# A change to a kernel

A Trainium2 kernel in raw Bass. Each change is traced through the code before it is run; then its result is given, and at the end why.

## The inputs

From the reference program:

~~~python
kernel_name = 'mk_dlrm_tower_d1_rec_r8_e086f3'
~~~

The reference program's inputs, by name, type and shape:

~~~text
dense_ctx: float32 [512, 16]
ids: int32 [512, 39]
tbl_0: float32 [125000, 16]
tbl_1: float32 [12500, 16]
tbl_2: float32 [12500, 16]
tbl_3: float32 [12500, 16]
tbl_4: float32 [1000, 16]
tbl_5: float32 [12500, 16]
tbl_6: float32 [1000, 16]
tbl_7: float32 [12500, 16]
tbl_8: float32 [125000, 16]
tbl_9: float32 [1250, 16]
tbl_10: float32 [1000, 16]
tbl_11: float32 [12500, 16]
tbl_12: float32 [1250, 16]
tbl_13: float32 [1250, 16]
tbl_14: float32 [1250, 16]
tbl_15: float32 [125000, 16]
tbl_16: float32 [1250, 16]
tbl_17: float32 [1250, 16]
tbl_18: float32 [1000, 16]
tbl_19: float32 [1250, 16]
tbl_20: float32 [1000, 16]
tbl_21: float32 [12500, 16]
tbl_22: float32 [12500, 16]
tbl_23: float32 [1250, 16]
tbl_24: float32 [1000, 16]
tbl_25: float32 [1250, 16]
tbl_26: float32 [12500, 16]
tbl_27: float32 [1000, 16]
tbl_28: float32 [1000, 16]
tbl_29: float32 [12500, 16]
tbl_30: float32 [12500, 16]
tbl_31: float32 [1250, 16]
tbl_32: float32 [12500, 16]
tbl_33: float32 [1000, 16]
tbl_34: float32 [12500, 16]
tbl_35: float32 [1000, 16]
tbl_36: float32 [12500, 16]
tbl_37: float32 [125000, 16]
tbl_38: float32 [1250, 16]
W_top1: float32 [400, 512]
b_top1: float32 [512]
W_top2: float32 [512, 256]
b_top2: float32 [256]
W_top3: float32 [256, 1]
L0_rec_f0: float32 [1521, 128]
L0_rec_f1: float32 [4992, 128]
L0_rec_f2: float32 [4992, 128]
~~~

## The kernel

This version passes the check below. Parts that the changes do not touch are left out, as marked.

~~~python
from contextlib import ExitStack
import numpy as np
import concourse.bass as bass
from concourse import mybir
BATCH, FIELDS, DIM, CROSS, CONTEXT = 512, 39, 16, 128, 16
HIDDEN1, HIDDEN2 = 512, 256
P = 128
GROUPS = P // FIELDS
GF = GROUPS * FIELDS
SPT = P // DIM
SPS = SPT * GROUPS
TILES = BATCH // SPT
STEPS = -(-TILES // GROUPS)
LAST_TILES = TILES - (STEPS - 1) * GROUPS
SHIFTS = (FIELDS + 1) // 2
PAIR_CHUNKS = -(-SHIFTS // GROUPS)
AGAIN = PAIR_CHUNKS * GROUPS - 1
FCOLS = FIELDS + 1
YF = 4
Y_CHUNKS = -(-FIELDS // YF)
Y_BANKS = 5
W1_BEGUN = 5
FIRST_CHUNKS = 3
FIRST_PARTS = [0, 3, 6, SPT]
FIRST_COLS = GROUPS * DIM
WARM_UP = 19
SHIFTED = (FIELDS + PAIR_CHUNKS - 1) * GROUPS
S_BUFS = (PAIR_CHUNKS + 1) * GROUPS * P // BATCH
W2_FIELDS = 3
MLP_LOADS = 12
# ... lines 31 to 33 left out
INIT_V, INIT_G, MULT_V, ADD_V, ADD_G = range(5)
KIND = [INIT_V, INIT_G, MULT_V, ADD_V, ADD_G, MULT_V, ADD_V, ADD_G, MULT_V, ADD_V]
SLOT = {c: i for i, c in enumerate(c for c in range(Y_CHUNKS) if KIND[c] in (ADD_V, ADD_G))}
def chunk_fields(c):
    return min(YF, FIELDS - c * YF)
PRODUCTS = sum(k != MULT_V for k in KIND)
PRODUCTS_TO = [sum(k != MULT_V for k in KIND[:c + 1]) for c in range(Y_CHUNKS)]
V_STEPS = [chunk_fields(c) if KIND[c] == MULT_V else 1 if KIND[c] == ADD_V else 0
           for c in range(Y_CHUNKS)]
V_OPS_TO = [sum(V_STEPS[:c + 1]) for c in range(Y_CHUNKS)]
V_OPS = V_OPS_TO[-1]
G_OPS_TO = [sum(k == ADD_G for k in KIND[:c + 1]) for c in range(Y_CHUNKS)]
G_OPS = G_OPS_TO[-1]
AT_ROWS = 2
AT_MULTIPLY = [2, 3, 5, 8, 11, 14, 17]
AT_SUM = [7, 10, 13, 16, 19, 22, 25]
AT_R0 = 29
AT_ROWS_FIRST = 16
AT_MULTIPLY_FIRST = [18, 20, 21, 22, 24, 25, 26]
AT_SUM_FIRST = [21, 22, 23, 25, 26, 27, 28]
AT_MULTIPLY_SECOND = [7, 9, 11, 13, 15, 17, 19]
AT_SUM_SECOND = [10, 13, 15, 17, 19, 21, 24]
FIRST_ADDS_AT = {5: 4, 8: 7}
AT_EXPAND = 2
TILE_ROWS_AT = {2: 1, 4: 2}
TILE_SPREAD_AT = {2: 1, 11: 2}
TILE_SPREAD_ON_AT = {3: 1, 12: 2}
TILE_PAIRS_AT = {3: 1, 12: 2}
TILE_PAIRS_ON_AT = {4: 1, 13: 2}
TILE_SUMS_AT = {6: 1, 15: 2}
TILE_SUMS_ON_AT = {7: 1, 17: 2}
def w1_piece(i):
    return slice(i * YF * CROSS, min((i + 1) * YF, FIELDS) * CROSS)
def multiplies_at(s):
    if isinstance(s, int) and s < 2:
        return AT_MULTIPLY_SECOND if s else AT_MULTIPLY_FIRST
    return AT_MULTIPLY
def rows_at(s):
    return AT_ROWS_FIRST if isinstance(s, int) and s == 0 else AT_ROWS
def is_first(s):
    return isinstance(s, int) and s == 0
def sums_at(s):
    if isinstance(s, int) and s < 2:
        return AT_SUM_SECOND if s else AT_SUM_FIRST
    return AT_SUM
PAIR_BUFS = 3
GATHERS_BEGUN = 4
TAKEN_FROM = 3
FIRST_DIAG = 3
GATHERS_AT = [(4, 5), (6,), (7,), (0,), (1, 2), (3,)]
FIRST_GATHERS_AT = [
    [[(1, tuple(range(SPT)))], [], [(2, (0, 1, 2, 3))], [(2, (4, 5))], [(2, (6, 7))], []],
    [[(3, (0, 1))], [(3, (2, 3))], [(3, (4, 5))], [(3, (6, 7))], [(4, (0, 1))], [(4, (2, 3))]],
]
AT_FOLD, AT_X2 = 2, 3
AT_S = 8
FIRST_S_AT = {25: 0, 28: 1}
R1_LATE = 2
H1_ON_POOL = 3
def program(nc, ids, offsets, table, identity, spread, w0_upper, w0_lower, w1, w2, dense, wt1,
            wt1_context, bt1, wt2, bt2, wt3, out):
    f32, f32r, i32 = mybir.dt.float32, mybir.dt.float32r, mybir.dt.int32
    ALU, ACT, AX = mybir.AluOpType, mybir.ActivationFunctionType, mybir.AxisListType
    ctx = ExitStack()
    with ctx:
        def sb(name, shape, dtype):
            return ctx.enter_context(nc.sbuf_tensor(name, shape, dtype))
        def ps(name):
            return ctx.enter_context(nc.psum_tensor(name, [P, 512], f32))
        def sem(name):
            return ctx.enter_context(nc.semaphore(name))
# ... lines 105 to 111 left out
        with ExitStack() as until_layer_2:
            w1_lo = until_layer_2.enter_context(
                nc.sbuf_tensor("w1_lo", [P, FIELDS * CROSS], f32r))
        with ExitStack() as until_w2_rounded:
            w2_raw = until_w2_rounded.enter_context(
                nc.sbuf_tensor("w2_raw", [P, FIELDS * CROSS], f32))
# ... lines 118 to 124 left out
        wt3_sb = sb("wt3_sb", [P, HIDDEN2 // P], f32)
        bt1_sb = sb("bt1_sb", [P, HIDDEN1 // P], f32)
        bt2_sb = sb("bt2_sb", [P, HIDDEN2 // P], f32)
# ... lines 128 to 131 left out
        x0_rows = sb("x0_rows", [P, 2, GROUPS, FCOLS], f32)
# ... lines 133 to 141 left out
        with ExitStack() as until_rounded:
            S = until_rounded.enter_context(nc.sbuf_tensor("S", [P, FCOLS, BATCH], f32))
# ... lines 144 to 155 left out
        with ExitStack() as early:
            def sb_early(name, shape, dtype):
                return early.enter_context(nc.sbuf_tensor(name, shape, dtype))
# ... lines 159 to 162 left out
        h2 = acc_v
# ... lines 164 to 170 left out
        LAYER_FIELDS = 2 * cols + 2
        y_sb = y_row[0:1, :]
        y_ps = [ps(f"y_ps{i}") for i in range(Y_BANKS)]
        rows_ps = ps("rows_ps")
        x1_ps = ps("x1_ps")
        s_ps = ps("s_ps")
        h_ps, h2_ps, r2_ps = [rows_ps, x1_ps, y_ps[1], y_ps[2]], y_ps[3:], y_ps[0]
        scratch = [nc.dram_tensor(f"x0_scratch{i}", [FIELDS + AGAIN, GROUPS * P], f32).ap()
                   for i in range(2)]
        first_ids_loaded, ids_loaded = sem("first_ids_loaded"), sem("ids_loaded")
        w0_loaded = sem("w0_loaded")
# ... lines 182 to 197 left out
        x0_loaded = sem("x0_loaded")
# ... lines 199 to 202 left out
        ones_set = sem("ones_set")
# ... lines 204 to 208 left out
        rows_copied = sem("rows_copied")
# ... lines 210 to 212 left out
        x1_lo_ready = sem("x1_lo_ready")
        r0_ready = sem("r0_ready")
# ... lines 215 to 228 left out
        h1_made, h2_made, y_made = sem("h1_made"), sem("h2_made"), sem("y_made")
# ... lines 230 to 232 left out
        h2_ready = [sem("h2_by_scalar"), sem("h2_by_vector")]
        y_ready, out_written = sem("y_ready"), sem("out_written")
        def loads_to(s):
            return s * 2 * 16 - 16
        def gathers_to(par, pair):
            return (pair + par) * SPT * 16
        def tile_parts(s):
            return s + GROUPS
        def writes_to(par, pair):
            return (pair + par) * 2 * 16
        def pair_rows(c):
            return GF
        def wait(engine, semaphore, value):
            if not isinstance(value, int) or value > 0:
                engine.wait_ge(semaphore, value)
        def y_bank(c):
            return y_ps[c % Y_BANKS]
        def rep_bank(t):
            return (y_ps[0] if t == 0 else s_ps)[0:GF, 0:P]
        def shifted_place(c):
            if c < FIRST_CHUNKS:
                return s_ps[0:GF, (c + 1) * P:(c + 2) * P]
            return rows_ps[0:GF, (c - FIRST_CHUNKS) * P:(c - FIRST_CHUNKS + 1) * P]
        def wait_chunk_used(engine, c, n):
            if KIND[c] == MULT_V:
                wait(engine, v_op, n * V_OPS + V_OPS_TO[c])
            else:
                wait(engine, prod_ready, n * PRODUCTS + PRODUCTS_TO[c])
        def tiles_of(s):
            return LAST_TILES if isinstance(s, int) and s == STEPS - 1 else GROUPS
        def has(s, ahead):
            return not isinstance(s, int) or s + ahead < STEPS
        def run_steps(engine, step, last_pairs=1):
            step(0, 0, 0)
            step(1, 1, 0)
            with engine.Fori(1, STEPS // 2 - last_pairs) as k:
                step(k * 2, 0, k)
                step(k * 2 + 1, 1, k)
            for s in range(STEPS - 2 * last_pairs, STEPS):
                step(s, s % 2, s // 2)
        block = ctx.enter_context(nc.Block())
        @block.sync
        def _(sp):
# ... lines 276 to 287 left out
            def load_later():
                for dst, src in ((wt1_sb[:, :, :], wt1), (wt2_sb[:, :, :], wt2),
                                 (wt3_sb[:, :], wt3), (bt1_sb[:, :], bt1), (bt2_sb[:, :], bt2),
                                 (w2_whole[:, :], w2[:, 0:W2_WHOLE * CROSS])):
                    sp.dma_start(dst, src).then_inc(mlp_loaded, 16)
                for i in range(3):
                    rows = slice(i * CONTEXT, (i + 1) * CONTEXT)
                    sp.dma_start(wt1_context_raw[rows, :], wt1_context).then_inc(mlp_loaded, 16)
                    sp.dma_start(dense_raw[rows, :], dense).then_inc(mlp_loaded, 16)
            def to_scratch(s, par, pair):
                sp.wait_ge(gather_done[par], gathers_to(par, pair))
                sp.sem_inc(sp_waits_over, 1)
                if not isinstance(s, int) or s > 2:
                    sp.wait_ge(x0_loaded, loads_to(s - 2))
                for w, fields in enumerate((FIELDS, AGAIN)):
                    written = bass.AP(tensor=scratch[par].tensor, offset=w * FIELDS * GROUPS * P,
                                      ap=[[GROUPS * P, fields], [P, GROUPS], [1, P]])
                    sp.dma_start(written, gathered[0:fields * GROUPS, par, :]).then_inc(
                        scratch_written[par], 16)
# ... lines 307 to 323 left out
            def to_scratch_and_back(s, par, pair):
                to_scratch(s, par, pair)
                back(s, par, pair)
            def diag(s, par, pair, samples=range(SPT)):
                sp.wait_ge(rows_copied, tile_parts(s))
                sp.sem_inc(sp_waits_over, 1)
                wait(sp, s_made, (s - 1) * GROUPS)
                sp.sem_inc(sp_waits_over, 1)
                for b in samples:
                    rows = slice(b * DIM, (b + 1) * DIM)
                    sp.dma_start(x0_diag[rows, par, :, b * FCOLS:(b + 1) * FCOLS],
                                 x0_rows[rows, par, :, :]).then_inc(diag_loaded[par], 16)
            sp.wait_ge(diag_cleared, 1)
            to_scratch(1, 1, 0)
# ... lines 338 to 341 left out
            to_scratch_and_back(2, 0, 1)
            diag(2, 0, 1)
            to_scratch_and_back(3, 1, 1)
            load_later()
            with sp.Fori(2, STEPS // 2) as k:
                diag(k * 2 - 1, 1, k - 1)
                to_scratch_and_back(k * 2, 0, k)
# ... lines 349 to 353 left out
            for i in range(len(W2_LOADS) - 1):
                cols = slice(W2_LOADS[i] * W2_FIELDS * CROSS, W2_LOADS[i + 1] * W2_FIELDS * CROSS)
                sp.dma_start(w2_raw[:, cols], w2[:, cols]).then_inc(w2_loaded[i], 16)
            sp.wait_ge(y_ready, 1)
            sp.dma_start(out, y_sb[:, :]).then_inc(out_written, 16)
            sp.wait_ge(out_written, 16)
        @block.gpsimd
        def _(gp):
            def take_rows(s, par, pair):
                wait(gp, gather_done[par], gathers_to(par, pair - 1))
                gp.sem_inc(waits_over, 1)
                nc.gpsimd.tensor_copy(
                    rows_now[:, par, :],
                    rows_sb[:, bass.ds(s * SPT, SPT)]).then_inc(rows_taken, 1)
# ... lines 368 to 381 left out
            def add(s, par, t, c):
                n, tp = s * GROUPS + t, (par * GROUPS + t) % 2
                width = chunk_fields(c) * CROSS
                gp.wait_ge(prod_ready, n * PRODUCTS + PRODUCTS_TO[c])
                wait(gp, g_op, n * G_OPS + G_OPS_TO[c] - 1)
                nc.gpsimd.tensor_tensor(acc_g[:, tp, 0:width], acc_g[:, tp, 0:width],
                                        prod[:, SLOT[c], 0:width], ALU.add).then_inc(g_op, 1)
# ... lines 389 to 431 left out
        def _(act):
            def copy_rows(s, par, pair):
                tiles = tiles_of(s)
                act.wait_ge(transposed, s)
                wait(act, v_op, (s - 1) * GROUPS * V_OPS)
                wait(act, diag_loaded[par], pair * SPT * 16)
                nc.scalar.activation(
                    x0_rows[:, par, 0:tiles, 0:FIELDS],
                    rows_ps[:, 0:GF].rearrange("p (f t) -> p t f", t=GROUPS)[:, 0:tiles, :],
                    ACT.Copy).then_inc(rows_copied, 1)
            def round_x1(s, par):
                width = tiles_of(s) * P
                act.wait_ge(pairs_used, s * PAIR_CHUNKS)
                nc.scalar.activation(x1_hi[:, par, 0:width], x1_ps[:, 0:width],
                                     ACT.Copy).then_inc(x1_hi_ready, 1)
            def copy_rep(t):
                act.wait_ge(x0_spread, t * 3 + (1 if t == 0 else 2))
                wait(act, first_pairs, t * 2)
                nc.scalar.activation(first_rep, rep_bank(t), ACT.Copy).then_inc(rep_ready, 1)
            def copy_tile_rows(t):
                act.wait_ge(transposed_first, t + 1)
                nc.scalar.activation(x0_rows[:, 0, t, 0:FIELDS],
                                     x1_ps[:, GROUPS * P:GROUPS * P + FIELDS],
                                     ACT.Copy).then_inc(rows_copied, 1)
            def round_tile(t):
                act.wait_ge(first_summed, t + 1)
                cols = slice(t * P, (t + 1) * P)
                nc.scalar.activation(x1_hi[:, 0, cols], x1_ps[:, cols],
                                     ACT.Copy).then_inc(x1_hi_ready, 1)
            def copy_s(s, t):
                n = s * GROUPS + t
                act.wait_ge(s_made, n + 1)
                nc.scalar.activation(
                    S[:, :, bass.ds(s * SPS + t * SPT, SPT)],
                    s_ps[:, 0:SPT * FCOLS].rearrange("p (b f) -> p f b", f=FCOLS),
                    ACT.Copy).then_inc(s_copied, 1)
            def multiply(s, par, t, c):
                n, tp = s * GROUPS + t, (par * GROUPS + t) % 2
# ... lines 470 to 486 left out
            def step(s, par, pair):
                if not is_first(s):
                    act.wait_ge(rows_copied, tile_parts(s))
                for t in range(tiles_of(s)):
                    if is_first(s):
                        act.wait_ge(rows_copied, t + 1)
                    for c in range(Y_CHUNKS):
                        at = t * Y_CHUNKS + c
                        if KIND[c] != MULT_V:
                            multiply(s, par, t, c)
                        if is_first(s):
                            if at + W1_BEGUN < Y_CHUNKS:
                                round_w1(at + W1_BEGUN)
                            if at in TILE_ROWS_AT:
                                copy_tile_rows(TILE_ROWS_AT[at])
                            if at in TILE_SPREAD_AT:
                                copy_rep(TILE_SPREAD_AT[at])
                            if at in TILE_SUMS_ON_AT:
                                round_tile(TILE_SUMS_ON_AT[at])
                        if has(s, 1):
# ... lines 507 to 519 left out
            def round_w1(i):
                cols = w1_piece(i)
                act.wait_ge(w1_loaded[i], 16)
                nc.scalar.activation(w1_hi[:, cols], w1_raw[:, cols],
                                     ACT.Copy).then_inc(w1_hi_ready, 1)
            copy_rep(0)
            act.wait_ge(ones_set, 1)
            copy_tile_rows(0)
            round_w1(0)
            round_w1(1)
            round_tile(0)
            for i in range(2, W1_BEGUN):
                round_w1(i)
            run_steps(act, step)
            def round_w2(i):
                cols = slice(i * W2_FIELDS * CROSS, (i + 1) * W2_FIELDS * CROSS)
                if i in W2_LOADS:
                    act.wait_ge(w2_loaded[W2_LOADS.index(i)], 16)
                nc.scalar.activation(w2_hi[:, cols], w2_raw[:, cols],
                                     ACT.Copy).then_inc(w2_hi_ready, 1)
            act.wait_ge(mlp_loaded, MLP_LOADS * 16)
            nc.scalar.activation(wt1_context_parts[:, :], wt1_context_raw[:, :],
                                 ACT.Copy).then_inc(context_rounded, 1)
            nc.scalar.activation(dense_parts[:, :], dense_raw[:, :],
                                 ACT.Copy).then_inc(context_rounded, 1)
# ... lines 545 to 556 left out
            act.wait_ge(mlp_loaded, MLP_LOADS * 16)
            act.wait_ge(s_used, LAYER_FIELDS)
            nc.scalar.activation(wt2_hi, wt2_sb[:, :, :], ACT.Copy).then_inc(wt_hi_ready, 1)
            nc.scalar.activation(wt1_hi, wt1_sb[:, 2, :], ACT.Copy).then_inc(wt_hi_ready, 1)
            act.wait_ge(r2_made, 1)
            nc.scalar.activation(r2_hi, r2_ps[:, :], ACT.Copy).then_inc(r2_hi_ready, 1)
            for m in range(HIDDEN1 // P):
                act.wait_ge(h1_made, m + 1)
                nc.scalar.activation(h1_hi[:, m, :], h_ps[m][:, :], ACT.Relu,
                                     bias=bt1_sb[:, m:m + 1]).then_inc(h1_hi_ready, 1)
            act.wait_ge(h2_made, 1)
            nc.scalar.activation(h2[:, 0, :], h2_ps[0][:, :], ACT.Relu,
                                 bias=bt2_sb[:, 0:1]).then_inc(h2_ready[0], 1)
        @block.vector
        def _(dve):
            def multiply_pairs(s, par, c):
                width, rows, buf = tiles_of(s) * P, pair_rows(c), c % PAIR_BUFS
                begin = c * GROUPS * P
                shifted = x0_shifted[0:rows, begin:begin + width]
                if isinstance(s, int) and s == 1 and c < FIRST_CHUNKS:
                    dve.wait_ge(x0_first_loaded, 2 * 16)
                else:
                    dve.wait_ge(x0_loaded, loads_to(s))
                if c >= PAIR_BUFS:
                    dve.wait_ge(pairs_used, (s - 1) * PAIR_CHUNKS + c - PAIR_BUFS + 1)
                elif isinstance(s, int) and s == 1:
                    dve.wait_ge(first_summed, GROUPS)
                else:
                    dve.wait_ge(pairs_used, (s - 2) * PAIR_CHUNKS + max(
                        i for i in range(PAIR_CHUNKS) if i % PAIR_BUFS == c) + 1)
                nc.vector.tensor_tensor(pairs[0:rows, buf, 0:width], x0_rep[0:rows, 0:width],
                                        shifted, ALU.mult).then_inc(pairs_ready, 1)
            def expand_tile(t):
                begin, end = FIRST_PARTS[t], FIRST_PARTS[t + 1]
                dve.wait_ge(first_done[t], (end - begin) * 16)
                shape = [GF, end - begin, GROUPS, DIM]
                into = by_tile[:, begin * FIRST_COLS:end * FIRST_COLS]
                rows = first_gathered[:, begin * DIM:end * DIM]
                nc.vector.tensor_tensor(
                    into.rearrange("p (g j d) -> p g j d", g=end - begin, j=GROUPS),
                    rows.rearrange("p (g d) -> p g d", d=DIM).unsqueeze(2).to_broadcast(shape),
                    group_mask.unsqueeze(1).unsqueeze(3).to_broadcast(shape),
                    ALU.mult).then_inc(by_tile_ready, 1)
            def multiply_tile(t, begin, end):
                dve.wait_ge(rep_ready, t + 1)
                dve.wait_ge(x0_spread, t * 3 + (2 if begin == 0 else 3))
                wait(dve, first_summed, t)
                bank = s_ps[0:GF, P:4 * P] if begin == 0 else rows_ps[0:GF, :]
                count = end - begin
                nc.vector.tensor_tensor(
                    pairs_flat[:, begin * P:end * P].rearrange("p (c w) -> p c w", w=P),
                    bank.rearrange("p (c w) -> p c w", w=P),
                    first_rep.unsqueeze(1).to_broadcast([GF, count, P]),
                    ALU.mult).then_inc(first_pairs, 1)
            def rest_of_tile(t):
                cols = slice(t * P, (t + 1) * P)
                dve.wait_ge(x1_hi_ready, t + 1)
                nc.vector.tensor_tensor(x1_lo[:, 0, cols], x1_ps[:, cols], x1_hi[:, 0, cols],
                                        ALU.subtract).then_inc(x1_lo_ready, 1)
            def sum_tile(t):
                nc.vector.tensor_reduce(
                    r0[:, t * SPT:(t + 1) * SPT],
                    x1_ps[:, t * P:(t + 1) * P].rearrange("p (b d) -> p b d", d=DIM),
                    axis=AX.X, op=ALU.add).then_inc(r0_ready, 1)
            def rest_of_x1(s, par):
                width = tiles_of(s) * P
                dve.wait_ge(x1_hi_ready, tile_parts(s))
                nc.vector.tensor_tensor(x1_lo[:, par, 0:width], x1_ps[:, 0:width],
                                        x1_hi[:, par, 0:width], ALU.subtract).then_inc(x1_lo_ready, 1)
            def sum_x1(s, par):
                tiles = tiles_of(s)
                nc.vector.tensor_reduce(
                    r0[:, bass.ds(s * SPS, tiles * SPT)],
                    x1_ps[:, 0:tiles * P].rearrange("p (b d) -> p b d", d=DIM),
                    axis=AX.X, op=ALU.add).then_inc(r0_ready, 1)
            def steps_on(lane, c):
                before = max((i for i in range(c) if V_STEPS[i]), default=None)
                if before is None:
                    return 0
                done = lane + 1 if KIND[before] == MULT_V else 1
                return V_OPS_TO[before] - V_STEPS[before] + done
# ... lines 638 to 655 left out
            def add_product(c):
                width = chunk_fields(c) * CROSS
                dve.wait_ge(prod_ready, PRODUCTS_TO[c])
                wait(dve, g_op, G_OPS_TO[c] - 1)
                nc.vector.tensor_tensor(acc_g[:, 0, 0:width], acc_g[:, 0, 0:width],
                                        prod[:, SLOT[c], 0:width], ALU.add).then_inc(g_op, 1)
            def merge(n, tp):
                dve.wait_ge(v_op, (n + 1) * V_OPS)
                dve.wait_ge(g_op, (n + 1) * G_OPS)
                nc.vector.tensor_tensor(acc_v[:, tp, :], acc_v[:, tp, :], acc_g[:, tp, :],
                                        ALU.add).then_inc(folded, 1)
            def fold(n, tp):
                dve.wait_ge(folded, n * 2 + 1)
                nc.vector.tensor_tensor(acc_v[:, tp, 0:2 * CROSS], acc_v[:, tp, 0:2 * CROSS],
                                        acc_v[:, tp, 2 * CROSS:4 * CROSS], ALU.add).then_inc(folded, 1)
            def make_x2(n, tp):
                dve.wait_ge(folded, n * 2 + 2)
                wait(dve, s_made, n - 1)
                nc.vector.tensor_tensor(x2[:, tp, :], acc_v[:, tp, 0:CROSS],
                                        acc_v[:, tp, CROSS:2 * CROSS], ALU.add).then_inc(x2_ready, 1)
            def rest_of_w1(i):
                cols = w1_piece(i)
                dve.wait_ge(w1_hi_ready, i + 1)
                nc.vector.tensor_tensor(w1_lo[:, cols], w1_raw[:, cols], w1_hi[:, cols],
                                        ALU.subtract).then_inc(w1_lo_ready, 1)
            def step(s, par, pair):
                if not is_first(s):
                    dve.wait_ge(rows_copied, tile_parts(s))
                for t in range(tiles_of(s)):
                    if is_first(s):
                        dve.wait_ge(rows_copied, t + 1)
                    for c in range(Y_CHUNKS):
# ... lines 688 to 690 left out
                        if is_first(s):
# ... lines 692 to 696 left out
                                multiply_tile(TILE_PAIRS_AT[at], 0, FIRST_CHUNKS)
                            if at in TILE_PAIRS_ON_AT:
                                multiply_tile(TILE_PAIRS_ON_AT[at], FIRST_CHUNKS, PAIR_CHUNKS)
                            if at in FIRST_ADDS_AT:
                                add_product(FIRST_ADDS_AT[at])
                            if at in TILE_SUMS_ON_AT:
                                rest_of_tile(TILE_SUMS_ON_AT[at])
                                sum_tile(TILE_SUMS_ON_AT[at])
                        n, before = s * GROUPS + t, (par * GROUPS + t + 1) % 2
                        if c == AT_FOLD and (t or not isinstance(s, int) or s):
                            fold(n - 1, before)
                        if c == AT_X2 and (t or not isinstance(s, int) or s):
                            make_x2(n - 1, before)
                        if has(s, 1):
                            if at in multiplies_at(s):
                                multiply_pairs(s + 1, 1 - par, multiplies_at(s).index(at))
                            if at == sums_at(s)[-1]:
                                rest_of_x1(s + 1, 1 - par)
                            if at == AT_R0:
                                sum_x1(s + 1, 1 - par)
                    merge(n, (par * GROUPS + t) % 2)
            nc.vector.memset(x0_rows[:, :, :, FIELDS:FCOLS], 1.0).then_inc(ones_set, 1)
            nc.vector.memset(x0_diag[:, :, :, :], 0.0).then_inc(diag_cleared, 1)
            dve.wait_ge(spread_loaded, 16)
            expand_tile(0)
            dve.wait_ge(w0_loaded, 32)
            nc.vector.tensor_tensor(w0[:, :], w0_raw[0], w0_raw[1], ALU.add).then_inc(w0_ready, 1)
            multiply_tile(0, 0, FIRST_CHUNKS)
            multiply_tile(0, FIRST_CHUNKS, PAIR_CHUNKS)
            rest_of_w1(0)
            rest_of_tile(0)
            rest_of_w1(1)
            sum_tile(0)
            rest_of_w1(2)
            expand_tile(1)
            for i in range(3, W1_BEGUN):
                rest_of_w1(i)
            run_steps(dve, step)
            fold(TILES - 1, (TILES - 1) % 2)
            make_x2(TILES - 1, (TILES - 1) % 2)
# ... lines 737 to 741 left out
            def rest_of_w2(i):
                cols = slice(i * W2_FIELDS * CROSS, (i + 1) * W2_FIELDS * CROSS)
                dve.wait_ge(w2_hi_ready, i - W2_LOADS[0] + 1)
                nc.vector.tensor_tensor(w2_lo[:, cols], w2_raw[:, cols], w2_hi[:, cols],
                                        ALU.subtract).then_inc(w2_lo_ready, 1)
# ... lines 747 to 765 left out
            for m in range(HIDDEN1 // P):
                dve.wait_ge(h1_hi_ready, m + 1)
                nc.vector.tensor_scalar(h1[:, m, :], h_ps[m][:, :], bt1_sb[:, m:m + 1], 0.0,
                                        ALU.add, ALU.max).then_inc(h1_whole, 1)
            dve.wait_ge(h1_whole, HIDDEN1 // P)
            for m in range(H1_ON_POOL, HIDDEN1 // P):
                nc.vector.tensor_tensor(h1_lo[:, m, :], h1[:, m, :], h1_hi[:, m, :],
                                        ALU.subtract).then_inc(h1_lo_ready[1], 1)
            dve.wait_ge(h2_made, 2)
            nc.vector.tensor_scalar(h2[:, 1, :], h2_ps[1][:, :], bt2_sb[:, 1:2], 0.0,
                                    ALU.add, ALU.max).then_inc(h2_ready[1], 1)
            dve.wait_ge(y_made, 1)
            nc.vector.tensor_copy(y_sb[:, :], s_ps[0:1, :]).then_inc(y_ready, 1)
        @block.tensor
        def _(pe):
            mm = nc.tensor.matmul
            def transpose_rows(s, par, pair):
                pe.wait_ge(gather_done[par], gathers_to(par, pair))
                if isinstance(s, int) and s == 1:
                    pe.wait_ge(first_pairs, GROUPS * 2)
                else:
                    pe.wait_ge(rows_copied, tile_parts(s - 1))
                nc.tensor.transpose(rows_ps[:, 0:GF], gathered[:, par, :],
                                    identity_sb[:, :]).then_inc(transposed, 1)
            def sum_pairs(s, par, c):
                width, rows, i = tiles_of(s) * P, pair_rows(c), (s - 1) * PAIR_CHUNKS + c
                if c == 0:
                    pe.wait_ge(r0_ready, tile_parts(s - 1))
                out, buf = x1_ps[:, 0:width], c % PAIR_BUFS
                w = slice(c * CROSS, (c + 1) * CROSS)
                first, final = c == 0, c == PAIR_CHUNKS - 1
                pe.wait_ge(pairs_ready, i + 1)
                mm(out, w0[0:rows, w], pairs[0:rows, buf, 0:width], start=first,
                   stop=final).then_inc(pairs_used, 1)
            def y_chunk(s, par, t, c):
                n, width = s * GROUPS + t, chunk_fields(c) * CROSS
                if c >= Y_BANKS:
                    wait_chunk_used(pe, c - Y_BANKS, n)
                elif not isinstance(n, int) or n > 0:
                    wait_chunk_used(pe, c + Y_CHUNKS - Y_BANKS, n - 1)
                if isinstance(s, int) and s == 0 and t == 0:
                    pe.wait_ge(w1_lo_ready, c + 1)
                y = y_bank(c)[:, 0:width]
                w = slice(c * YF * CROSS, c * YF * CROSS + width)
                hi, lo = x1_hi[:, par, t * P:(t + 1) * P], x1_lo[:, par, t * P:(t + 1) * P]
                mm(y, hi, w1_hi[:, w], start=True, stop=False)
                mm(y, hi, w1_lo[:, w], start=False, stop=False)
                mm(y, lo, w1_hi[:, w], start=False, stop=True).then_inc(
                    y_for_vector if KIND[c] == MULT_V else y_for_scalar, 1)
            def make_s(s, par, pair, t):
                n, tp = s * GROUPS + t, (par * GROUPS + t) % 2
                pe.wait_ge(x2_ready, n + 1)
                pe.wait_ge(diag_loaded[par], (pair + 1) * SPT * 16)
                wait(pe, s_copied, n)
                if isinstance(n, int) and n == 0:
                    pe.wait_ge(first_pairs, GROUPS * 2 - 1)
                mm(s_ps[:, 0:SPT * FCOLS], x2[:, tp, :], x0_diag[:, par, t, :],
                   start=True, stop=True).then_inc(s_made, 1)
            def step(s, par, pair):
                if not is_first(s):
                    pe.wait_ge(x1_hi_ready, tile_parts(s))
                    pe.wait_ge(x1_lo_ready, tile_parts(s))
                for t in range(tiles_of(s)):
                    if is_first(s):
                        pe.wait_ge(x1_hi_ready, t + 1)
                        pe.wait_ge(x1_lo_ready, t + 1)
                    for c in range(Y_CHUNKS):
                        at = t * Y_CHUNKS + c
                        y_chunk(s, par, t, c)
# ... lines 835 to 846 left out
                        if has(s, 1):
                            if at == rows_at(s):
                                transpose_rows(s + 1, 1 - par, pair + par)
                            if at in sums_at(s):
                                sum_pairs(s + 1, 1 - par, sums_at(s).index(at))
                        if is_first(s):
                            if at in FIRST_S_AT:
                                make_s(s, par, pair, FIRST_S_AT[at])
                        elif c == AT_S:
                            if t > 0:
                                make_s(s, par, pair, t - 1)
                            elif not isinstance(s, int) or s > 0:
                                make_s(s - 1, 1 - par, pair - 1 + par, GROUPS - 1)
            def tile_cols(t):
                return by_tile[:, t * P:(t + 1) * P]
            def tile_rows(t):
                pe.wait_ge(by_tile_ready, t + 1)
                wait(pe, rows_copied, t)
                if t > 0:
                    pe.wait_ge(r0_ready, 1)
                mm(x1_ps[:, GROUPS * P:GROUPS * P + FIELDS], tile_cols(t),
                   repeated_to[:, 0:GF:GROUPS], start=True, stop=True).then_inc(transposed_first, 1)
            def repeat_tile(t):
                if t > 0:
                    pe.wait_ge(first_pairs, t * 2 - 1)
                mm(rep_bank(t), repeated_to, tile_cols(t), start=True,
                   stop=True).then_inc(x0_spread, 1)
            def shift_tile(t, begin, end):
                wait(pe, first_pairs, t * 2 - 1 if begin == 0 else t * 2)
                for c in range(begin, end):
                    last = mm(shifted_place(c), shifted_to[:, c * GROUPS:c * GROUPS + GF],
                              tile_cols(t), start=True, stop=True)
                last.then_inc(x0_spread, 1)
            def sum_tile_pairs(t, begin, end):
                if t == 0:
                    pe.wait_ge(rows_copied, 1)
                else:
                    pe.wait_ge(rows_copied, GROUPS)
                    pe.wait_ge(r0_ready, t)
                pe.wait_ge(first_pairs, t * 2 + (1 if begin == 0 else 2))
                for c in range(begin, end):
                    last = mm(x1_ps[:, t * P:(t + 1) * P], w0[:, c * CROSS:(c + 1) * CROSS],
                              pairs_flat[:, c * P:(c + 1) * P], start=c == 0,
                              stop=c == PAIR_CHUNKS - 1)
                if end == PAIR_CHUNKS:
                    last.then_inc(first_summed, 1)
            pe.wait_ge(identity_loaded, 16)
            for _ in range(WARM_UP):
                mm(y_ps[4][0:GF, 0:GF], identity_sb[:, :], identity_sb[:, :], start=True, stop=True)
            pe.wait_ge(spread_loaded, 16)
            pe.wait_ge(by_tile_ready, 1)
            repeat_tile(0)
            shift_tile(0, 0, FIRST_CHUNKS)
            tile_rows(0)
            shift_tile(0, FIRST_CHUNKS, PAIR_CHUNKS)
            pe.wait_ge(w0_ready, 1)
            sum_tile_pairs(0, 0, FIRST_CHUNKS)
            sum_tile_pairs(0, FIRST_CHUNKS, PAIR_CHUNKS)
            run_steps(pe, step)
            def units_of(m):
                return slice(m * P, (m + 1) * P)
            def hidden_from_r0(m):
                mm(h_ps[m][:, :], wt1_sb[:, 0, units_of(m)], r0[:, :], start=True, stop=False)
            def hidden_from_r1(m):
                mm(h_ps[m][:, :], wt1_sb[:, 1, units_of(m)], S[:, FIELDS, :], start=False, stop=False)
            pe.wait_ge(mlp_loaded, MLP_LOADS * 16)
            pe.wait_ge(r0_ready, tile_parts(STEPS - 1))
            pe.wait_ge(rows_copied, tile_parts(STEPS - 1))
            hidden_from_r0(0)
            hidden_from_r0(1)
# ... lines 917 to 943 left out
            def hidden_from_r2(m, rest):
                if rest:
                    mm(h_ps[m][:, :], wt1_hi[:, units_of(m)], r2_lo, start=False,
                       stop=True).then_inc(h1_made, 1)
                else:
                    mm(h_ps[m][:, :], wt1_hi[:, units_of(m)], r2_hi, start=False, stop=False)
                    mm(h_ps[m][:, :], wt1_lo[:, units_of(m)], r2_hi, start=False, stop=False)
# ... lines 951 to 967 left out
            for m in range(HIDDEN2 // P):
                for k in range(HIDDEN1 // P):
                    if k < H1_ON_POOL:
                        pe.wait_ge(h1_lo_ready[0], k + 1)
                    else:
                        pe.wait_ge(h1_lo_ready[1], k - H1_ON_POOL + 1)
                    last = mm(h2_ps[m][:, :], wt2_hi[:, k, units_of(m)], h1_lo[:, k, :],
                              start=False, stop=k == HIDDEN1 // P - 1)
                last.then_inc(h2_made, 1)
            for m in range(HIDDEN2 // P):
                pe.wait_ge(h2_ready[m], 1)
                last = mm(s_ps[0:1, :], wt3_sb[:, m:m + 1], h2[:, m, :],
                          start=m == 0, stop=m == HIDDEN2 // P - 1)
            last.then_inc(y_made, 1)
def pair_layout(w0):
    w0 = w0.reshape(FIELDS, FIELDS, CROSS)
    upper = np.zeros((FIELDS, GROUPS, PAIR_CHUNKS, CROSS), np.float32)
    lower = np.zeros((FIELDS, GROUPS, PAIR_CHUNKS, CROSS), np.float32)
    f = np.arange(FIELDS)
    for s in range(SHIFTS):
        j, c = s // PAIR_CHUNKS, s % PAIR_CHUNKS
        upper[:, j, c] = w0[f, (f + s) % FIELDS]
        if s:
            lower[:, j, c] = w0[(f + s) % FIELDS, f]
    return upper.reshape(GF, -1), lower.reshape(GF, -1)
def kernel(**inputs):
# ... lines 994 to 1007 left out
    at = np.arange(SHIFTED)
# ... lines 1009 to 1011 left out
    def by_g(w):
        return w.reshape(FIELDS, CROSS, CROSS).transpose(1, 0, 2)
# ... lines 1014 to 1034 left out
    args = [nc.dram_tensor(k, v.shape, mybir.dt.from_np(v.dtype), kind="ExternalInput").ap()
            for k, v in arrays.items()]
    out = nc.dram_tensor("out_y", (1, BATCH), mybir.dt.float32, kind="ExternalOutput").ap()
# ... lines 1038 to 1041 left out
~~~

## The check

Each version is built for the chip and then run in the instruction-level simulator with its race detector on. The run must end, and the outputs must be finite and agree with the reference within bounds. A version can fail by a data race, a semaphore race, a deadlock, NaN or inf, wrong values, a read of memory that it has not written, or a refusal by the build. The simulator fills memory that was never written with NaN and refuses most reads of bytes that still belong to an earlier tile. The race detector takes semaphore waits and drains, with what follows from them, as order. Queue order serves between TensorE's matmuls and transposes, except in the row-tile case below; on another engine it does not order a compute instruction's write after an earlier compute instruction's read, whatever the distance. It also counts as data races, when nothing orders them, two engines on one PSUM bank and 32-partition quadrant, reads included; two matmuls from different row tiles of one tiling mode into one bank and quadrant; and two Pool instructions in which different Q7 cores both read or both write the same 16 partitions, the cores being counted from each operand's start partition. A wait on an engine's compute instruction covers its earlier compute instructions. Most reads of SBUF or PSUM bytes last written under another tensor's name are refused, padding included.

## Change 1, to the kernel above

~~~diff
--- before.py
+++ after.py
@@ -49,25 +49,30 @@
 AT_SUM = [7, 10, 13, 16, 19, 22, 25]
 AT_R0 = 29
 AT_ROWS_FIRST = 16
-AT_MULTIPLY_FIRST = [18, 20, 21, 22, 24, 25, 26]
-AT_SUM_FIRST = [21, 22, 23, 25, 26, 27, 28]
+AT_MULTIPLY_FIRST = [22, 23, 24, 24, 25, 26, 27]
+AT_SUM_FIRST = [24, 25, 26, 27, 28, 28, 29]
 AT_MULTIPLY_SECOND = [7, 9, 11, 13, 15, 17, 19]
 AT_SUM_SECOND = [10, 13, 15, 17, 19, 21, 24]
 FIRST_ADDS_AT = {5: 4, 8: 7}
-AT_EXPAND = 2
-TILE_ROWS_AT = {2: 1, 4: 2}
-TILE_SPREAD_AT = {2: 1, 11: 2}
-TILE_SPREAD_ON_AT = {3: 1, 12: 2}
-TILE_PAIRS_AT = {3: 1, 12: 2}
-TILE_PAIRS_ON_AT = {4: 1, 13: 2}
-TILE_SUMS_AT = {6: 1, 15: 2}
-TILE_SUMS_ON_AT = {7: 1, 17: 2}
+AT_EXPAND = 4
+TILE_ROWS_AT = {4: 1, 12: 2}
+TILE_SPREAD_AT = {4: 1, 11: 2}
+TILE_SPREAD_ON_AT = {5: 1, 12: 2}
+TILE_COPIES_AT = {2: 1, 11: 2}
+TILE_ROWS_COPIED_AT = {2: 1, 12: 2}
+TILE_PAIRS_AT = {2: 1, 12: 2}
+TILE_PAIRS_ON_AT = {3: 1, 13: 2}
+TILE_SUMS_AT = {7: 1, 15: 2}
+TILE_SUMS_ON_AT = {8: 1, 17: 2}
+TILE_RESTS_AT = {5: 1, 17: 2}
 def w1_piece(i):
     return slice(i * YF * CROSS, min((i + 1) * YF, FIELDS) * CROSS)
 def multiplies_at(s):
     if isinstance(s, int) and s < 2:
         return AT_MULTIPLY_SECOND if s else AT_MULTIPLY_FIRST
     return AT_MULTIPLY
+def chunks_at(places, at):
+    return [c for c in range(PAIR_CHUNKS) if places[c] == at]
 def rows_at(s):
     return AT_ROWS_FIRST if isinstance(s, int) and s == 0 else AT_ROWS
 def is_first(s):
@@ -83,13 +88,14 @@
 GATHERS_AT = [(4, 5), (6,), (7,), (0,), (1, 2), (3,)]
 FIRST_GATHERS_AT = [
     [[(1, tuple(range(SPT)))], [], [(2, (0, 1, 2, 3))], [(2, (4, 5))], [(2, (6, 7))], []],
-    [[(3, (0, 1))], [(3, (2, 3))], [(3, (4, 5))], [(3, (6, 7))], [(4, (0, 1))], [(4, (2, 3))]],
+    [[(3, (0, 1, 2))], [(3, (3, 4))], [(3, (5, 6, 7))], [], [(4, (0, 1))], [(4, (2, 3))]],
 ]
 AT_FOLD, AT_X2 = 2, 3
 AT_S = 8
-FIRST_S_AT = {25: 0, 28: 1}
+FIRST_S_AT = {26: 0, 29: 1}
 R1_LATE = 2
-H1_ON_POOL = 3
+HALVES = [slice(0, BATCH // 2), slice(BATCH // 2, BATCH)]
+H1_ON_POOL = 2
 def program(nc, ids, offsets, table, identity, spread, w0_upper, w0_lower, w1, w2, dense, wt1,
             wt1_context, bt1, wt2, bt2, wt3, out):
     f32, f32r, i32 = mybir.dt.float32, mybir.dt.float32r, mybir.dt.int32
@@ -175,6 +181,7 @@
         x1_ps = ps("x1_ps")
         s_ps = ps("s_ps")
         h_ps, h2_ps, r2_ps = [rows_ps, x1_ps, y_ps[1], y_ps[2]], y_ps[3:], y_ps[0]
+        out_ps = [s_ps[0:1, 0:BATCH // 2], rows_ps[0:1, 0:BATCH // 2]]
         scratch = [nc.dram_tensor(f"x0_scratch{i}", [FIELDS + AGAIN, GROUPS * P], f32).ap()
                    for i in range(2)]
         first_ids_loaded, ids_loaded = sem("first_ids_loaded"), sem("ids_loaded")
@@ -249,6 +256,10 @@
             return y_ps[c % Y_BANKS]
         def rep_bank(t):
             return (y_ps[0] if t == 0 else s_ps)[0:GF, 0:P]
+        def rows_place(t):
+            if t == 0:
+                return y_ps[Y_BANKS - 1][:, 0:FIELDS]
+            return x1_ps[:, GROUPS * P:GROUPS * P + FIELDS]
         def shifted_place(c):
             if c < FIRST_CHUNKS:
                 return s_ps[0:GF, (c + 1) * P:(c + 2) * P]
@@ -342,6 +353,7 @@
             to_scratch_and_back(2, 0, 1)
             diag(2, 0, 1)
             to_scratch_and_back(3, 1, 1)
+            sp.wait_ge(x0_loaded, loads_to(3))
             load_later()
             with sp.Fori(2, STEPS // 2) as k:
                 diag(k * 2 - 1, 1, k - 1)
@@ -354,7 +366,7 @@
             for i in range(len(W2_LOADS) - 1):
                 cols = slice(W2_LOADS[i] * W2_FIELDS * CROSS, W2_LOADS[i + 1] * W2_FIELDS * CROSS)
                 sp.dma_start(w2_raw[:, cols], w2[:, cols]).then_inc(w2_loaded[i], 16)
-            sp.wait_ge(y_ready, 1)
+            sp.wait_ge(y_ready, 2)
             sp.dma_start(out, y_sb[:, :]).then_inc(out_written, 16)
             sp.wait_ge(out_written, 16)
         @block.gpsimd
@@ -450,8 +462,7 @@
                 nc.scalar.activation(first_rep, rep_bank(t), ACT.Copy).then_inc(rep_ready, 1)
             def copy_tile_rows(t):
                 act.wait_ge(transposed_first, t + 1)
-                nc.scalar.activation(x0_rows[:, 0, t, 0:FIELDS],
-                                     x1_ps[:, GROUPS * P:GROUPS * P + FIELDS],
+                nc.scalar.activation(x0_rows[:, 0, t, 0:FIELDS], rows_place(t),
                                      ACT.Copy).then_inc(rows_copied, 1)
             def round_tile(t):
                 act.wait_ge(first_summed, t + 1)
@@ -497,10 +508,10 @@
                         if is_first(s):
                             if at + W1_BEGUN < Y_CHUNKS:
                                 round_w1(at + W1_BEGUN)
-                            if at in TILE_ROWS_AT:
-                                copy_tile_rows(TILE_ROWS_AT[at])
-                            if at in TILE_SPREAD_AT:
-                                copy_rep(TILE_SPREAD_AT[at])
+                            if at in TILE_ROWS_COPIED_AT:
+                                copy_tile_rows(TILE_ROWS_COPIED_AT[at])
+                            if at in TILE_COPIES_AT:
+                                copy_rep(TILE_COPIES_AT[at])
                             if at in TILE_SUMS_ON_AT:
                                 round_tile(TILE_SUMS_ON_AT[at])
                         if has(s, 1):
@@ -523,11 +534,11 @@
                 nc.scalar.activation(w1_hi[:, cols], w1_raw[:, cols],
                                      ACT.Copy).then_inc(w1_hi_ready, 1)
             copy_rep(0)
-            act.wait_ge(ones_set, 1)
-            copy_tile_rows(0)
             round_w1(0)
             round_w1(1)
             round_tile(0)
+            act.wait_ge(ones_set, 1)
+            copy_tile_rows(0)
             for i in range(2, W1_BEGUN):
                 round_w1(i)
             run_steps(act, step)
@@ -567,6 +578,8 @@
             act.wait_ge(h2_made, 1)
             nc.scalar.activation(h2[:, 0, :], h2_ps[0][:, :], ACT.Relu,
                                  bias=bt2_sb[:, 0:1]).then_inc(h2_ready[0], 1)
+            act.wait_ge(y_made, 1)
+            nc.scalar.activation(y_sb[:, HALVES[0]], out_ps[0], ACT.Copy).then_inc(y_ready, 1)
         @block.vector
         def _(dve):
             def multiply_pairs(s, par, c):
@@ -697,19 +710,19 @@
                                 multiply_tile(TILE_PAIRS_AT[at], 0, FIRST_CHUNKS)
                             if at in TILE_PAIRS_ON_AT:
                                 multiply_tile(TILE_PAIRS_ON_AT[at], FIRST_CHUNKS, PAIR_CHUNKS)
+                            if at in TILE_RESTS_AT:
+                                rest_of_tile(TILE_RESTS_AT[at])
+                                sum_tile(TILE_RESTS_AT[at])
                             if at in FIRST_ADDS_AT:
                                 add_product(FIRST_ADDS_AT[at])
-                            if at in TILE_SUMS_ON_AT:
-                                rest_of_tile(TILE_SUMS_ON_AT[at])
-                                sum_tile(TILE_SUMS_ON_AT[at])
                         n, before = s * GROUPS + t, (par * GROUPS + t + 1) % 2
                         if c == AT_FOLD and (t or not isinstance(s, int) or s):
                             fold(n - 1, before)
                         if c == AT_X2 and (t or not isinstance(s, int) or s):
                             make_x2(n - 1, before)
                         if has(s, 1):
-                            if at in multiplies_at(s):
-                                multiply_pairs(s + 1, 1 - par, multiplies_at(s).index(at))
+                            for i in chunks_at(multiplies_at(s), at):
+                                multiply_pairs(s + 1, 1 - par, i)
                             if at == sums_at(s)[-1]:
                                 rest_of_x1(s + 1, 1 - par)
                             if at == AT_R0:
@@ -727,10 +740,9 @@
             rest_of_tile(0)
             rest_of_w1(1)
             sum_tile(0)
-            rest_of_w1(2)
+            for i in range(2, W1_BEGUN):
+                rest_of_w1(i)
             expand_tile(1)
-            for i in range(3, W1_BEGUN):
-                rest_of_w1(i)
             run_steps(dve, step)
             fold(TILES - 1, (TILES - 1) % 2)
             make_x2(TILES - 1, (TILES - 1) % 2)
@@ -772,10 +784,11 @@
                 nc.vector.tensor_tensor(h1_lo[:, m, :], h1[:, m, :], h1_hi[:, m, :],
                                         ALU.subtract).then_inc(h1_lo_ready[1], 1)
             dve.wait_ge(h2_made, 2)
-            nc.vector.tensor_scalar(h2[:, 1, :], h2_ps[1][:, :], bt2_sb[:, 1:2], 0.0,
-                                    ALU.add, ALU.max).then_inc(h2_ready[1], 1)
-            dve.wait_ge(y_made, 1)
-            nc.vector.tensor_copy(y_sb[:, :], s_ps[0:1, :]).then_inc(y_ready, 1)
+            for half in HALVES:
+                nc.vector.tensor_scalar(h2[:, 1, half], h2_ps[1][:, half], bt2_sb[:, 1:2], 0.0,
+                                        ALU.add, ALU.max).then_inc(h2_ready[1], 1)
+            dve.wait_ge(y_made, 2)
+            nc.vector.tensor_copy(y_sb[:, HALVES[1]], out_ps[1]).then_inc(y_ready, 1)
         @block.tensor
         def _(pe):
             mm = nc.tensor.matmul
@@ -805,11 +818,15 @@
                     wait_chunk_used(pe, c + Y_CHUNKS - Y_BANKS, n - 1)
                 if isinstance(s, int) and s == 0 and t == 0:
                     pe.wait_ge(w1_lo_ready, c + 1)
+                    if c == Y_BANKS - 1:
+                        pe.wait_ge(rows_copied, 1)
                 y = y_bank(c)[:, 0:width]
                 w = slice(c * YF * CROSS, c * YF * CROSS + width)
                 hi, lo = x1_hi[:, par, t * P:(t + 1) * P], x1_lo[:, par, t * P:(t + 1) * P]
                 mm(y, hi, w1_hi[:, w], start=True, stop=False)
                 mm(y, hi, w1_lo[:, w], start=False, stop=False)
+                if is_first(s) and c == 0:
+                    pe.wait_ge(x1_lo_ready, t + 1)
                 mm(y, lo, w1_hi[:, w], start=False, stop=True).then_inc(
                     y_for_vector if KIND[c] == MULT_V else y_for_scalar, 1)
             def make_s(s, par, pair, t):
@@ -828,7 +845,6 @@
                 for t in range(tiles_of(s)):
                     if is_first(s):
                         pe.wait_ge(x1_hi_ready, t + 1)
-                        pe.wait_ge(x1_lo_ready, t + 1)
                     for c in range(Y_CHUNKS):
                         at = t * Y_CHUNKS + c
                         y_chunk(s, par, t, c)
@@ -847,8 +863,8 @@
                         if has(s, 1):
                             if at == rows_at(s):
                                 transpose_rows(s + 1, 1 - par, pair + par)
-                            if at in sums_at(s):
-                                sum_pairs(s + 1, 1 - par, sums_at(s).index(at))
+                            for i in chunks_at(sums_at(s), at):
+                                sum_pairs(s + 1, 1 - par, i)
                         if is_first(s):
                             if at in FIRST_S_AT:
                                 make_s(s, par, pair, FIRST_S_AT[at])
@@ -862,9 +878,8 @@
             def tile_rows(t):
                 pe.wait_ge(by_tile_ready, t + 1)
                 wait(pe, rows_copied, t)
-                if t > 0:
-                    pe.wait_ge(r0_ready, 1)
-                mm(x1_ps[:, GROUPS * P:GROUPS * P + FIELDS], tile_cols(t),
+                wait(pe, r0_ready, t)
+                mm(rows_place(t), tile_cols(t),
                    repeated_to[:, 0:GF:GROUPS], start=True, stop=True).then_inc(transposed_first, 1)
             def repeat_tile(t):
                 if t > 0:
@@ -878,10 +893,8 @@
                               tile_cols(t), start=True, stop=True)
                 last.then_inc(x0_spread, 1)
             def sum_tile_pairs(t, begin, end):
-                if t == 0:
-                    pe.wait_ge(rows_copied, 1)
-                else:
-                    pe.wait_ge(rows_copied, GROUPS)
+                if t > 0:
+                    pe.wait_ge(rows_copied, t + 1)
                     pe.wait_ge(r0_ready, t)
                 pe.wait_ge(first_pairs, t * 2 + (1 if begin == 0 else 2))
                 for c in range(begin, end):
@@ -897,11 +910,11 @@
             pe.wait_ge(by_tile_ready, 1)
             repeat_tile(0)
             shift_tile(0, 0, FIRST_CHUNKS)
-            tile_rows(0)
             shift_tile(0, FIRST_CHUNKS, PAIR_CHUNKS)
             pe.wait_ge(w0_ready, 1)
             sum_tile_pairs(0, 0, FIRST_CHUNKS)
             sum_tile_pairs(0, FIRST_CHUNKS, PAIR_CHUNKS)
+            tile_rows(0)
             run_steps(pe, step)
             def units_of(m):
                 return slice(m * P, (m + 1) * P)
@@ -974,11 +987,12 @@
                     last = mm(h2_ps[m][:, :], wt2_hi[:, k, units_of(m)], h1_lo[:, k, :],
                               start=False, stop=k == HIDDEN1 // P - 1)
                 last.then_inc(h2_made, 1)
-            for m in range(HIDDEN2 // P):
-                pe.wait_ge(h2_ready[m], 1)
-                last = mm(s_ps[0:1, :], wt3_sb[:, m:m + 1], h2[:, m, :],
-                          start=m == 0, stop=m == HIDDEN2 // P - 1)
-            last.then_inc(y_made, 1)
+            pe.wait_ge(h2_ready[0], 1)
+            for half, y in zip(HALVES, out_ps):
+                mm(y, wt3_sb[:, 0:1], h2[:, 0, half], start=True, stop=False)
+            for i, (half, y) in enumerate(zip(HALVES, out_ps)):
+                pe.wait_ge(h2_ready[1], i + 1)
+                mm(y, wt3_sb[:, 1:2], h2[:, 1, half], start=False, stop=True).then_inc(y_made, 1)
 def pair_layout(w0):
     w0 = w0.reshape(FIELDS, FIELDS, CROSS)
     upper = np.zeros((FIELDS, GROUPS, PAIR_CHUNKS, CROSS), np.float32)
~~~

### Trace

1. Hunks in order.
- Constants: step-0 multiply/sum places move. The single-tile tables split: PE spreads at 4/11 and 5/12, ACT copies at 2/11 and 2/12, DVE pairs at 2/12 and 3/13, sums at 7/15 and 8/17, DVE rests at 5/17. `chunks_at` allows two chunks at one place.
- `FIRST_GATHERS_AT` regroups gather 3. `FIRST_S_AT` becomes 26/29. `HALVES` is new. `H1_ON_POOL` goes from 3 to 2.
- `out_ps`: halves in banks `s_ps` and `rows_ps`. `rows_place(0)` is `y_ps[4]`, otherwise `x1_ps`.
- SP: wait on `x0_loaded` before `load_later`, and `y_ready` 2.
- ACT: prelude order, copy tables, copy of output half 0.
- DVE: rest/sum at `TILE_RESTS_AT`, prelude order, `h2` in halves, copy of output half 1.
- PE: `rows_copied` 1 before chunk 4, `x1_lo_ready` moved inside chunk 0, `tile_rows(0)` last in the prelude, waits in `tile_rows` and `sum_tile_pairs` changed, output matmuls split.

2. Numbers: GROUPS 3, GF 117, TILES 64, STEPS 22, PAIR_CHUNKS 7, Y_CHUNKS 10. PRODUCTS_TO = 1,2,2,3,4,4,5,6,6,7. V_OPS_TO = 0,0,4,5,5,9,10,10,14,15.

3. Prelude: is there a cycle? PE does the repeat, both shifts and the sums (which need `first_pairs` 1, 2), then `tile_rows(0)`. ACT does `copy_rep(0)`, w1 pieces 0 and 1, `round_tile(0)` on `first_summed` 1, then `copy_tile_rows(0)` on `transposed_first` 1. DVE gives both `first_pairs` before it waits on `x1_hi_ready` 1. Its w1 rests 2..4 wait for 3..5, which ACT gives after the row copy. That copy needs `ones_set`, DVE's first instruction. Everything moves forward.

4. Is `y_ps[4]` safe for the row tile? The warm-up matmuls and `tile_rows(0)` are both on PE, and the new one has `start=True`, so old bits there are cleared. ACT reads the bank after `transposed_first`. PE next writes it in chunk 4, behind `pe.wait_ge(rows_copied, 1)`; chunks 0 to 3 use other banks.

5. `sum_tile_pairs(0)` loses its `rows_copied` 1 wait. That wait guarded `x1_ps` against the row copy, and tile 0's rows no longer lie there. ACT's `round_tile(0)` read of `x1_ps` overlaps only PE work in `y_ps[4]`. DVE reads `x1_ps` only after `x1_hi_ready` 1, so ACT and DVE do not meet in that bank.

6. The x1_lo wait. Chunk 0 runs two matmuls on `hi`, then waits for t+1 before the `lo` one. For t=0 `w1_lo_ready` 1 covers w1 piece 0. For t=1 `x1_hi_ready` 2 precedes it. No other read of `x1_lo` precedes the new wait, and DVE's tile-1 write goes to columns 128:256 while tile 0 uses 0:128. Did the removed wait also guard a bank? Chunk 0 of tile 0 writes `y_ps[0]`, last read by `copy_rep(0)`, which `first_pairs` covers through `rep_ready`.

7. ACT at place 2 waits for rows and spread issued by PE at place 4. Deadlock? PE chunks 0..4 of tile 0 need `w1_lo_ready` up to 5 and `rows_copied` 1, all from the preludes. `tile_rows(1)` needs `by_tile_ready` 2 (`expand_tile(1)`, DVE prelude), `rows_copied` 1 and `r0_ready` 1. `repeat_tile(1)` needs `first_pairs` 1. `copy_rep(1)` asks `x0_spread` 5, the repeat plus the low shift. ACT goes on. DVE at 2 takes `rep_ready` 2. DVE at 3 asks 6: PE at 5, whose chunk 5 needs `prod_ready` 1 (ACT place 0) and `w1_lo_ready` 6 (DVE place 0). No cycle. The placement of PE's calls is partly left out.

8. DVE at place 5 calls `rest_of_tile(1)`, waiting for `x1_hi_ready` 2, given by ACT at place 8 after PE at place 8. This is the sharpest case. PE chunk 6: `prod_ready` 2, w1 rest 7 from DVE place 1. Chunk 7: `v_op` 4 from DVE place 2, w1 rest 8 from place 2. Chunk 8: `prod_ready` 3, w1 rest 9 from place 3. The sums need `first_pairs` 3 and 4 (DVE 2 and 3), `rows_copied` 2 (ACT 2) and `r0_ready` 1. ACT's products up to 7 need PE chunks only, as far as the printed part goes. Nothing up to PE 8 asks for DVE work after place 5, so DVE resumes. `add_product(4)` comes later, yet its users, tile 0's merge, later adds and ACT's product of chunk 4 in tile 1, come later still.

9. Tile 2 repeats this: spread at PE 11, `copy_rep(2)` at ACT 11, `x0_spread` 8. `multiply_tile(2)` at DVE 12 needs `first_summed` 2. `tile_rows(2)` at PE 12 needs `rows_copied` 2 and `r0_ready` 2; the latter covers DVE's tile-1 reads and, through `x1_hi_ready`, ACT's. Sums at 15 and 17 wait for `rows_copied` 3 and `r0_ready` 2. Chunk 17 asks `v_op` 19, given at DVE 12. Weakening GROUPS to t+1 for tile 1 is safe, because row tile 2 is now written later.

10. `expand_tile(2)` at 4 writes `by_tile` 288:384, while PE reads 128:256 for tile 1. Tile 2 is read from place 11 on. Disjoint.

11. Step-1 pairs inside step 0: multiplies at 22,23,24,24,25,26,27, sums at 24,25,26,27,28,28,29. Chunk 3 at DVE 24 needs `pairs_used` 1: PE 24, whose sum needs `pairs_ready` 1. Chunk 4 at 25 needs 2 (PE 25), chunk 5 at 26 needs 3 (PE 26, `pairs_ready` 3 from DVE 24), chunk 6 at 27 needs 4 (PE 27, `pairs_ready` 4 from DVE 24). PE 28 takes 5 and 6, PE 29 takes 7. `.index(at)` would have lost the duplicates; `chunks_at` yields both in order. The first sum waits for `r0_ready` 3. `rest_of_x1` and `sum_x1` both fall at 29, in that order, and PE at 29 needs neither.

12. `make_s(0)` at 26 needs `x2_ready` 1 (DVE 13), diag data and `first_pairs` 5. At 29 it needs `x2_ready` 2 (DVE 23) and `s_copied` 1. ACT's call of `copy_s` is left out. The diag for step 0 starts after `rows_copied` 3 at ACT 12, which depends on SP only through its first loads.

13. SP's added wait: `loads_to(3)` = 80, after the step-3 read back was issued. It is the full count of what was issued, so DMA completion meets it. Gather 3 still covers samples 0..7 once and 4 covers 0..3; the gather body is left out.

14. `H1_ON_POOL` 2: DVE makes m = 2, 3 with PE waits 1, 2, and PE's k<2 uses the other semaphore. Pool's loop is left out.

15. Output. `rows_ps` was `h_ps[0]`: its ACT and DVE readers finish before `h1_lo_ready`, which PE has passed. The groups open in two different banks. `h2_ready[1]` counts 1 and 2 from one engine. ACT reads `s_ps` after `y_made` 1 while PE writes `rows_ps`; DVE reads `rows_ps` after 2. The copies write disjoint halves of `y_sb`, and `y_ready` 2 needs both. Each is a one-PSUM-input copy to SBUF, legal on its engine.

16. Weighing: no fault found. The riskiest new access is row tile 0 in `y_ps[4]`, closed by `pe.wait_ge(rows_copied, 1)` before chunk 4. The riskiest wait is DVE's at place 5, closed by step 8. What remains open lies in the unprinted ACT, Pool and PE placements. The forecast is a pass.

Verdict before the run: it passes the check (chance of passing: 80 in 100).

### Result

The version passed the check. It also gave the right result on a Trainium2 chip.

## Why change 1 passed

A near version deadlocked:

~~~text
DeadlockException: Deadlock detected!
simulate(): machine quiescent with 13 timeline(s) still parked — deadlock:
  Core 0: ACT waits for PE, PE waits for DVE, DVE waits for ACT.
  The program has branches, so an instruction said to be still to come may never run.
  Core 0: ACT is stuck at I-998 (Activation, kernel.py:455): pairs_used (Sem149) is 5 and must be >= 7. PE I-3551 (Matmult, kernel.py:809) would add 1, but PE is stuck at it; 28 more instructions would add to it.
[cut]
~~~

From that version to this one:

~~~diff
--- before.py
+++ after.py
@@ -72,4 +72,6 @@
         return AT_MULTIPLY_SECOND if s else AT_MULTIPLY_FIRST
     return AT_MULTIPLY
+def chunks_at(places, at):
+    return [c for c in range(PAIR_CHUNKS) if places[c] == at]
 def rows_at(s):
     return AT_ROWS_FIRST if isinstance(s, int) and s == 0 else AT_ROWS
@@ -720,6 +722,6 @@
                             make_x2(n - 1, before)
                         if has(s, 1):
-                            if at in multiplies_at(s):
-                                multiply_pairs(s + 1, 1 - par, multiplies_at(s).index(at))
+                            for i in chunks_at(multiplies_at(s), at):
+                                multiply_pairs(s + 1, 1 - par, i)
                             if at == sums_at(s)[-1]:
                                 rest_of_x1(s + 1, 1 - par)
@@ -862,6 +864,6 @@
                             if at == rows_at(s):
                                 transpose_rows(s + 1, 1 - par, pair + par)
-                            if at in sums_at(s):
-                                sum_pairs(s + 1, 1 - par, sums_at(s).index(at))
+                            for i in chunks_at(sums_at(s), at):
+                                sum_pairs(s + 1, 1 - par, i)
                         if is_first(s):
                             if at in FIRST_S_AT:
~~~

The place most easily broken is step 0's pair work for step 1. `AT_MULTIPLY_FIRST = [22, 23, 24, 24, 25, 26, 27]` and `AT_SUM_FIRST = [24, 25, 26, 27, 28, 28, 29]` each name one place twice. `chunks_at(...)` issues both chunks there, in order, giving seven multiplies and seven sums.

The near version used `.index(at)`, which returns only the first match. DVE never issued chunk 3 and PE never issued chunk 5. DVE made six increments of `pairs_ready`. PE completed sums 0 to 4, so `pairs_used` is 5, as the message states. At place 29 the sum of chunk 6 asks for `pairs_ready` 7 and finds 6. The message names a PE Matmult as stuck; this one is the likely one. ACT, in `act.wait_ge(pairs_used, s * PAIR_CHUNKS)`, needs 7. DVE likely waits in `rest_of_x1(1)` for `x1_hi_ready` 4. That closes ACT, PE, DVE.

With both chunks issued, each wait has an earlier supplier: DVE's chunk 6 at 27 needs `pairs_used` 4, supplied by PE at 27, whose sum needs `pairs_ready` 4 from DVE at 24. The deciding rule comes from the code: the waits count all seven chunks, so every index must be issued. The message confirms it.

The trace in hindsight. Step 11 decided it: it walked the waits chunk by chunk and stated that `.index(at)` would have lost the duplicates, exactly the near version's fault. Step 10 closes thinly: "Disjoint" covers tile 1 only. For `repeat_tile(2)` at place 11, `first_pairs` 3 comes from DVE place 2, before the expansion at place 4. What orders it is PE's chunk 10: its wait for `v_op` 9 and its wait for `x1_lo_ready` 2 are both signalled from DVE place 5. Steps 7, 8, 9, 12, 13 and 14 rest partly on left-out placements or bodies. The pass settles those doubts for the checker; the reported chip result is one right output.

To carry over. When a schedule table places two chunks at one position, check that its lookup issues every index, since `.index` finds only the first, and recount the semaphore totals that later waits expect.
